# A change to a kernel

A Trainium2 kernel in raw Bass. Each change is traced through the code before it is run; then its result is given, and at the end why.

## The inputs

From the reference program:

~~~python
kernel_name = 'mk_gnn_resnorm_d2_gnn_r8_3d6af7'
~~~

The reference program's inputs, by name, type and shape:

~~~text
x: float32 [12500, 128]
src: int32 [400000]
dst: int32 [400000]
edge_attr_64: float32 [400000, 64]
L0_gnn_eps: float32 [1]
L0_gnn_W1: float32 [128, 128]
L0_gnn_b1: float32 [128]
L0_gnn_W2: float32 [128, 128]
L0_gnn_b2: float32 [128]
L1_gnn_W1: float32 [320, 128]
L1_gnn_b1: float32 [128]
L1_gnn_ln_g: float32 [128]
L1_gnn_ln_b: float32 [128]
L1_gnn_W2: float32 [128, 128]
L1_gnn_b2: float32 [128]
L1_gnn_gate_w: float32 [64, 1]
L1_gnn_gate_b: float32 [1]
L1_gnn_W_ih: float32 [384, 128]
L1_gnn_b_ih: float32 [384]
L1_gnn_W_hh: float32 [384, 128]
L1_gnn_b_hh: float32 [384]
~~~

## The kernel

This version passes the check below. Parts that the changes do not touch are left out, as marked.

~~~python
import concourse.bass as bass
from concourse import mybir
from contextlib import ExitStack
F32 = mybir.dt.float32
I32 = mybir.dt.int32
ALU = mybir.AluOpType
ACT = mybir.ActivationFunctionType
AX = mybir.AxisListType
P = 128
J = 5
G = P * J
W = 32
U = 4
WIDE = 256
LN_EPS = 1e-5
def kernel_body(nc, x, src, dst, edge_attr_64, L0_gnn_eps, L0_gnn_W1, L0_gnn_b1, L0_gnn_W2, L0_gnn_b2,
                    L1_gnn_W1, L1_gnn_b1, L1_gnn_ln_g, L1_gnn_ln_b, L1_gnn_W2, L1_gnn_b2, L1_gnn_gate_w,
                    L1_gnn_gate_b, L1_gnn_W_ih, L1_gnn_b_ih, L1_gnn_W_hh, L1_gnn_b_hh, out):
# ... lines 19 to 36 stand in the diff
    src_v = src.rearrange("(t p j) -> t p j", p=P, j=J)
    dst_v = dst.rearrange("(t p j) -> t p j", p=P, j=J)
    ef_v = edge_attr_64.rearrange("(t p j) d -> t p j d", p=P, j=J)
    with ExitStack() as ctx:
        def sb(name, shape, dt=F32):
            return ctx.enter_context(nc.sbuf_tensor(name, shape, dt))
        def ps(name, shape):
# ... lines 44 to 58 stand in the diff
        drel = sb("drel", [P, U, J])
        rings = sb("rings", [P, U * J * D + U * J * C])
        Gx = rings[:, 0:U * J * D].rearrange("p (u j d) -> p u j d", u=U, j=J)
        Ce = rings[:, U * J * D:].rearrange("p (u j c) -> p u j c", u=U, j=J)
        CTx = sb("CTx", [P, 2 * J * P])
        CT = CTx[0:C, :].rearrange("c (s e) -> c s e", s=2)
# ... lines 65 to 77 left out
        Sg = sb("Sg", [P, 2, J, W])
        msg = sb("msg", [P, 2, J, M])
# ... lines 80 to 87 stand in the diff
        b1c = sb("b1c", [P, 1])
# ... lines 89 to 96 left out
        lnb_c = sb("lnb_c", [P, 1])
# ... lines 98 to 139 stand in the diff
                s[name] = sem(name)
            return s[name]
        class Step:
            def __init__(self, static, i=None):
                self.static, self.i = static, i
            def back(self, lag):
                return Step(self.static - lag, self.i)
# ... lines 147 to 153 left out
            def lap(self):
                return self.static // U if self.i is None else self.i + self.static // U
            def since(self, first):
                return self.i is not None or self.static >= first
            def within(self, count):
                return self.i is not None or 0 <= self.static < count
        def turns(eng, count, lag, body, top=None, peel=2 * U):
# ... lines 161 to 171 left out
        def settled(eng):
            eng.sem_inc(S("settled"), 1)
# ... lines 174 to 176 left out
        def bases(eng, regs, t):
            eng.load(regs, base_i[0:1, bass.ds(t.t + OFF, U)])
# ... lines 179 to 186 stand in the diff
            @property
            def rows(self):
                return N - (NT - 1) * R if self.last else R
        def due(t, lag):
            b = t.back(lag)
            if b.slot or (b.i is None and not 0 <= b.lap < NT):
                return None
            return Tile(b.lap, b.i is None and b.lap == 0, b.i is None and b.lap == NT - 1)
        def tiles(eng, body):
            body(Tile(0, True, False))
# ... lines 197 to 210 stand in the diff
            return v.rearrange("(a d) -> a d", a=1)
# ... lines 212 to 231 left out
        def _(sp):
# ... lines 233 to 240 left out
            def load_group(layer, t):
                if t.since(U):
                    sp.wait_ge(S(f"gathered{layer}_{t.slot}"), t.lap * (16 * J))
                sp.dma_start(idx[:, t.slot, :], src_v[t.t, :, :]).then_inc(S(f"idx{layer}_{t.slot}"), 16)
                if t.since(U):
                    sp.wait_ge(S(f"onehot{layer}"), t.t - (U - 1))
                sp.dma_start(dsti[:, t.slot, :], dst_v[t.t, :, :]).then_inc(S(f"dst{layer}_{t.slot}"), 16)
# ... lines 248 to 271 left out
            with sp.Else():
# ... lines 273 to 276 left out
                def body(q):
                    load_x(q, xa, "xa_loaded", "x_turned")
                    load_x(q, xr, "xr_loaded", "z_made")
                    store_x1(q)
                    store_pq(q)
# ... lines 282 to 329 stand in the diff
            pool.iota(share_i[:, :], pattern=[[R // U, T]], base=0, channel_multiplier=0).then_inc(S("iota_made"), 1)
            pool.memset(ones[:, :], 1.0).then_inc(S("ones_made"), 1)
            pool.wait_ge(S("ones_made"), 1)
            pool.affine_select(out=ident[:, :], in_=ones[:, :], compare_op=ALU.is_equal, fill=0.0, base=0,
                               pattern=[[1, P]], channel_multiplier=-1).then_inc(S("ident_made"), 1)
            general = flag(pool)
            def gather(to, table, index, name):
                settled(pool)
                for j in range(J):
                    pool.indirect_dma_start(to[:, j, :], None, table,
                                            bass.IndirectOffsetOnAxis(ap=index[:, j:j + 1], axis=0)).then_inc(S(name), 16)
# ... lines 341 to 344 left out
                    def body(t, _):
                        pool.wait_ge(S(f"idx{layer}_{t.slot}"), (t.lap + 1) * 16)
                        if t.since(U):
                            pool.wait_ge(S("h_added" if layer else "sums_made0"), t.t - (U - 1))
                        gather(Gx[:, t.slot], table, idx[:, t.slot], f"gathered{layer}_{t.slot}")
# ... lines 350 to 357 left out
        def _(pe):
# ... lines 359 to 362 left out
            for a in range(0, T, 512):
                n = min(512, T - a)
                mm = pe.matmul(cp[:, a:a + n], ones[0:1, :], base_f[0:1, a:a + n], start=True, stop=True)
            mm.then_inc(S("base_spread"), 1)
            pe.wait_ge(S("consts"), 16 * len(consts))
            for a in range(2):
                for k in range(3):
                    mm = pe.transpose(hp[a][:, k * P:(k + 1) * P], Wg[:, a, k, :], ident[:, :])
# ... lines 371 to 373 left out
            def window_sums(layer, t):
# ... lines 375 to 379 left out
                for j in range(J):
                    if layer:
                        mm = pe.matmul(up[0:W, 0:M], Sg[:, t.slot % 2, j, :], msg[:, t.slot % 2, j, :],
# ... lines 383 to 444 left out
            with pe.Else():
                with pe.Fori(0, T) as t:
                    with pe.Fori(0, NW) as w:
                        pe.wait_ge(S("g_gathered0"), (t + 1) * (16 * J))
                        pe.wait_ge(S("g_wide0"), t * NW + w + 1)
                        for j in range(J):
                            mm = pe.matmul(cp[:, 0:WIDE], Gx[:, 0, j, :], wide[:, j, :], start=(j == 0), stop=(j == J - 1))
                        mm.then_inc(S("g_sums0"), 1)
                pe.wait_ge(S("g_summed0"), T + 1)
                def body(q):
                    turn_x(q)
                    hidden(q)
                    mlp(q)
                    turn_x1(q)
# ... lines 459 to 472 stand in the diff
                    if c.within(T):
                        pe.wait_ge(S("tile_copied"), c.t + 1)
                        pe.wait_ge(S(f"win_{c.slot}"), (c.lap + 1) * 16)
                        if c.since(2):
                            pe.wait_ge(S("h_added"), c.t - 1)
                            pe.wait_ge(S("ge_made"), c.t - 1)
                        for j in range(J):
# ... lines 480 to 502 stand in the diff
                            pe.matmul(cp[:, 0:WIDE], msg[:, 0, j, 0:D], wide[:, j, :], start=(j == 0), stop=(j == J - 1))
# ... lines 504 to 536 stand in the diff
            def copy_sums(layer, t):
                act.wait_ge(S(f"sums_made{layer}"), t.t + 1)
                if t.since(1):
                    act.wait_ge(S(f"sums_turned{layer}"), t.t)
                n = M if layer else D
                act.activation(Us[:, 0:n], up[0:W, 0:n], ACT.Copy).then_inc(S(f"sums_copied{layer}"), 1)
# ... lines 543 to 566 left out
            with act.Else():
                def body(q):
                    relu(q)
# ... lines 570 to 578 stand in the diff
                                       hp[k][:, HS[lo]:HS[lo] + (hi - lo) * (D + 1)].rearrange("p (j f) -> p j f", f=D + 1)[:, :, D:D + 1],
                                       ACT.Exp, scale=-1.0, bias=gbias[:, 1:2])
                a.then_inc(S(name), 1)
            def guess(k, sums, logs, name, n):
                for j in range(J):
                    a = act.activation(sq[:, j, :], h[:, k, j, :], ACT.Square, accum_out=ss[:, k, j:j + 1])
                a.then_inc(S(sums), 1)
                act.wait_ge(S(sums), n)
# ... lines 587 to 592 stand in the diff
                    b, c = t.back(1), t.back(3)
                    if c.within(T):
                        act.wait_ge(S("h_made"), c.t + 1)
                        if c.since(2):
                            act.wait_ge(S("msg_made"), c.t - 1)
# ... lines 598 to 653 stand in the diff
            v.tensor_reduce(fl[0:FR, 1:2], relv, AX.XY, ALU.min).then_inc(S("rel"), 1)
            v.wait_ge(S("rel"), 2)
            v.tensor_scalar(fl[0:FR, 3:4], fl[0:FR, 0:1], float(-(W - 1)), None, ALU.add).then_inc(S("rel"), 1)
            v.wait_ge(S("rel"), 3)
            v.scalar_tensor_tensor(fl[0:FR, 2:3], fl[0:FR, 1:2], -1.0, fl[0:FR, 3:4], ALU.mult, ALU.max).then_inc(S("range_rows"), 1)
            v.wait_ge(S("base_loaded"), 16)
            v.tensor_copy(base_f[:, :], base_i[0:1, OFF:OFF + T]).then_inc(S("base_float"), 1)
            v.wait_ge(S("range_row"), 1)
            v.wait_ge(S("iota_made"), 2)
            v.tensor_copy(share[:, :], share_i[:, :]).then_inc(S("rel"), 1)
# ... lines 664 to 683 left out
            def step(ins):
                steps[0] += 1
                ins.then_inc(S("tables"), 1)
            def after():
                v.wait_ge(S("tables"), steps[0])
# ... lines 689 to 729 left out
                    v.wait_ge(S("tile_turned" if layer else "sums_made0"), t.t - (U - 1))
# ... lines 731 to 810 left out
            regs = [v.alloc_register(f"dve_base{k}") for k in range(U)]
# ... lines 812 to 829 left out
            with v.Else():
# ... lines 831 to 836 left out
                def body(q):
                    y(q)
                    z(q)
                    x1_rows(q)
                    pq_rows(q)
# ... lines 842 to 873 stand in the diff
                v.tensor_scalar(g1[:, k, :], ge[:, k, :], 1.0, None, ALU.add).then_inc(S(name), 1)
            def newton_b(k, name):
                v.tensor_tensor(rc[:, k, :], ra[:, k, :], rb[:, k, :], ALU.mult)
                v.reciprocal(gate[:, k, :], g1[:, k, :]).then_inc(S(name), 1)
            def newton_c(k, name):
                v.scalar_tensor_tensor(r1[:, k, :], rc[:, k, :], 1.5, r0[:, k, :], ALU.add, ALU.mult).then_inc(S(name), 1)
# ... lines 880 to 886 stand in the diff
                lo, hi = ((0, 3), (3, J))[part]
# ... lines 888 to 895 stand in the diff
                    if d.within(T):
                        k = d.slot % 2
                        v.wait_ge(S("r0_made"), d.t + 1)
                        newton_a(k, "newton_a")
                    if c.within(T):
                        v.wait_ge(S("h_made"), c.t + 1)
                        v.wait_ge(S("ge_made"), c.t + 1)
                        v.wait_ge(S(f"gathered1_{c.slot}"), (c.lap + 1) * (16 * J))
                        if c.since(2):
                            v.wait_ge(S("scaled"), c.t - 1)
                        add_rows(hp[c.slot % 2], c.slot % 2, Gx[:, c.slot], 0)
                    if d.within(T):
                        v.wait_ge(S("newton_a"), d.t + 1)
# ... lines 909 to 914 stand in the diff
                        if d.since(2):
# ... lines 916 to 1001 stand in the diff
def kernel(**inputs):
# ... lines 1003 to 1016 left out
~~~

## The check

Each version is built for the chip and then run in the instruction-level simulator with its race detector on. The run must end, and the outputs must be finite and agree with the reference within bounds. A version can fail by a data race, a semaphore race, a deadlock, NaN or inf, wrong values, a read of memory that it has not written, or a refusal by the build. The simulator fills memory that was never written with NaN and refuses most reads of bytes that still belong to an earlier tile.

## Change 1, to the kernel above

~~~diff
--- before.py
+++ after.py
@@ -19,18 +19,16 @@
     N, D = x.shape
     E, ED = edge_attr_64.shape
     T = E // G
-    NB = -(-N // P)
-    NC = NB // 2
     R = N * U // T
     NT = -(-N // R)
-    NW = -(-NB * P // WIDE)
-    NPAD = NW * WIDE
+    NW = -(-N // WIDE)
+    NPAD = max(NW * WIDE, NT * R)
     C = ED + W
     M = D + 1
     FR, FG = 125, T // 125
     OFF = 1
     SLACK = 5
-    assert D == P and T * G == E and FR * FG == T and NB % 2 == 0 and R * T == N * U and R <= P
+    assert D == P and T * G == E and FR * FG == T and R * T == N * U and R <= P and N - 1 + W <= NT * R
     X1D = nc.dram_tensor("x1_rows", [NT * R, D], F32, kind="Internal").ap()
     PD = nc.dram_tensor("P_rows", [NT * R, D], F32, kind="Internal").ap()
     QD = nc.dram_tensor("Q_rows", [NT * R, D], F32, kind="Internal").ap()
@@ -44,15 +42,12 @@
             return ctx.enter_context(nc.psum_tensor(name, shape, F32))
         def sem(name):
             return ctx.enter_context(nc.semaphore(name))
-        aggT = sb("aggT", [P, max(NPAD, NT * R)])
+        aggT = sb("aggT", [P, NPAD])
         gsum = sb("gsum", [1, NPAD])
-        nodes = sb("nodes", [P, max(NB, 98), D])
+        scratch = sb("scratch", [P, 12256])
         base_bc = sb("base_bc", [P, T])
         base_i = sb("base_i", [1, T + OFF], I32)
-        mean = sb("mean", [P, NB])
-        rstd = sb("rstd", [P, NB])
-        rtmp = sb("rtmp", [P, NB])
-        rvar = sb("rvar", [P, NB])
+        rtmp = sb("rtmp", [1, 4])
         idx = sb("idx", [P, U, J], I32)
         idx2 = sb("idx2", [P, J], I32)
         dsti = sb("dsti", [P, U, J], I32)
@@ -80,8 +75,7 @@
         Us = sb("Us", [W, M])
         ident = sb("ident", [P, P])
         ones = sb("ones", [P, P])
-        nodes_flat = nodes[:, :, :].rearrange("p b d -> p (b d)")
-        iota_i = nodes_flat[:, 12000:12000 + WIDE].bitcast(I32)
+        iota_i = scratch[:, 12000:12000 + WIDE].bitcast(I32)
         iota = sb("iota", [P, WIDE])
         W1 = sb("W1", [P, D])
         W2 = sb("W2", [P, D])
@@ -98,42 +92,41 @@
         V2 = sb("V2", [P, D])
         b2row = sb("b2row", [1, 2, D])
         gbias = sb("gbias", [P, 2])
-        Wg = nodes_flat[:, 8000:8000 + 6 * D].rearrange("p (a c d) -> p a c d", a=2, c=3)
+        Wg = scratch[:, 8000:8000 + 6 * D].rearrange("p (a c d) -> p a c d", a=2, c=3)
         WgT = sb("WgT", [P, 2, 3 * D])
-        bi = nodes_flat[:, 9000:9000 + 3 * D]
-        bh = nodes_flat[:, 10000:10000 + 3 * D]
-        b1bc = nodes_flat[:, 6000:6000 + D]
-        b_bc = nodes_flat[:, 6200:6200 + D]
-        Wab = nodes_flat[:, 6400:6400 + 2 * D].rearrange("p (a d) -> p a d", a=2)
-        base_f = nodes_flat[0:1, 7000:7000 + T]
-        share_i = nodes_flat[0:1, 11000:11000 + T].bitcast(I32)
-        share = nodes_flat[0:1, 3300:3300 + T]
+        bi = scratch[:, 9000:9000 + 3 * D]
+        bh = scratch[:, 10000:10000 + 3 * D]
+        b1bc = scratch[:, 6000:6000 + D]
+        b_bc = scratch[:, 6200:6200 + D]
+        Wab = scratch[:, 6400:6400 + 2 * D].rearrange("p (a d) -> p a d", a=2)
+        base_f = scratch[0:1, 7000:7000 + T]
+        share_i = scratch[0:1, 11000:11000 + T].bitcast(I32)
+        share = scratch[0:1, 3300:3300 + T]
         gb = sb("gb", [P, 4 * D])
         fl = sb("fl", [P, 4])
         fl_i = sb("fl_i", [1, 2], I32)
         epsc = sb("epsc", [P, 1])
         zeros = sb("zeros", [P, R])
-        xb = Gx[:, :, 0:2, :]
-        xm = CTx[:, 0:8 * P].rearrange("p (s a n) -> p s a n", s=2, a=2)
-        gin = rings[:, 0:2048].rearrange("p (s a f) -> p s a f", s=2, a=2)
-        rz = rings[:, 2048:3072].rearrange("p (s a f) -> p s a f", s=2, a=2)
         wide = rings[:, 2 * J * D:2 * J * D + J * WIDE].rearrange("p (j w) -> p j w", j=J)
         assert J * WIDE <= 2 * J * D
-        bn = rings[:, 3100:3100 + NB * 6].rearrange("p (b k) -> p b k", k=6)
-        assert 3100 + NB * 6 <= 3712
-        x1s = rings[:, 3712:3712 + 4 * D].rearrange("p (s a d) -> p s a d", s=2, a=2)
         h_flat = h[:, :, :, :].rearrange("p s j d -> p (s j d)")
         xa, xr, zt, x1t = (h_flat[0:R, k * D:(k + 1) * D] for k in range(4))
         yT, hT, x1T = (h_flat[:, 4 * D + k * R:4 * D + (k + 1) * R] for k in range(3))
         PQ = h_flat[0:R, 6 * D:8 * D]
         st = h_flat[0:R, 8 * D:8 * D + 16]
         assert 3 * R <= 2 * D
-        nn = h_flat[:, 0:4 * D].rearrange("p (s a d) -> p s a d", s=2, a=2)
-        dd = h_flat[:, 4 * D:8 * D].rearrange("p (s a d) -> p s a d", s=2, a=2)
+        xa1, xr1, nn, t1, zd, z2t, ot = (scratch[0:R, k * D:(k + 1) * D] for k in range(7))
+        rz = scratch[0:R, 7 * D:9 * D]
+        xm = scratch[:, 9 * D:9 * D + 2 * R]
+        sq1 = scratch[0:R, 11 * D:11 * D + 16]
         hp = [ps(f"hp{i}", [P, 1024]) for i in range(2)]
         cp = ps("cp", [P, 1024])
         up = ps("up", [P, 512])
         vp = ps("vp", [P, 512])
+        xm_ps = up[:, 3 * P:3 * P + 2 * R] if 3 * P + 2 * R <= 512 else up[:, 512 - 2 * R:512]
+        assert 512 - 2 * R >= M and (J - 4) * P + 2 * D <= 512 and 2 * W + 2 * D <= 512
+        rz_ps = cp[0:R, J * P:J * P + 2 * D]
+        n_ps = vp[0:R, 2 * W:2 * W + 2 * D]
         s = {}
         def S(name):
             if name not in s:
@@ -179,8 +172,6 @@
             return [eng.snap(r, min_val=0, max_val=N - 1) for r in regs]
         def one_base(eng, t):
             return eng.value_load(base_i[0:1, t.t + OFF:t.t + OFF + 1], min_val=0, max_val=N - 1)
-        def blocks(t):
-            return bass.ds(t.t * 2, 2)
         class Tile:
             def __init__(self, n, first, last):
                 self.n, self.first, self.last = n, first, last
@@ -197,14 +188,12 @@
             with eng.Fori(1, NT - 1) as n:
                 body(Tile(n, False, False))
             body(Tile(NT - 1, False, True))
-        def cols(t):
-            return bass.ds(t.t * (2 * P), 2 * P)
         def hslots(k):
             return [512 * (j // 3) + (D + 1) * (j % 3) for j in range(J)]
         Y0 = (U - 1) + 4 + SLACK
-        LAG0, LAG1 = Y0 + 7, 8
-        PEEL0 = -(-LAG0 // U) * U
-        NPEEL = 4
+        Y1 = Y0 + 4
+        LAG0, LAG1 = Y0 + 6, Y1 + 10
+        PEEL0, PEEL1 = -(-LAG0 // U) * U, -(-LAG1 // U) * U
         HS = hslots(0)
         consts = []
         def row(v):
@@ -282,48 +271,46 @@
                 tiles(sp, body)
             sp.wait_ge(S("x1_stored"), 16 * NT)
             sp.wait_ge(S("pq_stored"), 32 * NT)
-            XB = 7
-            assert NB % XB == 0 and XB <= 2 * U
-            def load_x1(k):
-                n = NB // XB
-                sp.dma_start(nodes[:, k * n:(k + 1) * n, :],
-                             X1D[k * n * P:(k + 1) * n * P, :].rearrange("(b p) d -> p b d", p=P)).then_inc(S("x1_back"), 16)
+            def load_x1(q, to, name, used):
+                if not q.first:
+                    sp.wait_ge(S(used), q.n)
+                sp.dma_start(to, X1D[bass.ds(q.n * R, R), :]).then_inc(S(name), 16)
+            def store_out(q):
+                sp.wait_ge(S("out_made"), q.n + 1)
+                sp.dma_start(out[bass.ds(q.n * R, q.rows), :], ot[0:q.rows, :]).then_inc(S("out_stored"), 16)
             with sp.If(general == 0):
                 def body(t, base):
-                    if not t.within(T):
-                        return
-                    load_group(1, t)
-                    if t.since(U):
-                        sp.wait_ge(S("tile_turned"), t.t - (U - 1))
-                    sp.dma_start(Ce[:, t.slot, :, 0:ED], ef_v[t.t, :, :, :]).then_inc(S(f"ef_{t.slot}"), 16)
-                    if t.since(U):
-                        sp.wait_ge(S("h_made"), t.t - (U - 1))
-                    if base is None:
-                        base = one_base(sp, t)
-                    sp.dma_start(rhs[ED:C, t.slot, 0:D], QD[bass.ds(base, W), :]).then_inc(S(f"win_{t.slot}"), 16)
-                    if t.i is None and t.static < XB:
-                        load_x1(t.static)
+                    if t.within(T):
+                        load_group(1, t)
+                        if t.since(U):
+                            sp.wait_ge(S("tile_turned"), t.t - (U - 1))
+                        sp.dma_start(Ce[:, t.slot, :, 0:ED], ef_v[t.t, :, :, :]).then_inc(S(f"ef_{t.slot}"), 16)
+                        if t.since(U):
+                            sp.wait_ge(S("h_made"), t.t - (U - 1))
+                        if base is None:
+                            base = one_base(sp, t)
+                        sp.dma_start(rhs[ED:C, t.slot, 0:D], QD[bass.ds(base, W), :]).then_inc(S(f"win_{t.slot}"), 16)
+                    if due(t, Y1 - 2):
+                        load_x1(due(t, Y1 - 2), xa1, "xa1_loaded", "xm_mm")
+                    if due(t, Y1 + 4):
+                        load_x1(due(t, Y1 + 4), xr1, "xr1_loaded", "z2_made")
+                    if due(t, Y1 + 10):
+                        store_out(due(t, Y1 + 10))
                 regs = [sp.alloc_register(f"sp_base{k}") for k in range(U)]
-                turns(sp, T, 0, body, top=lambda t: bases(sp, regs, t))
+                turns(sp, T, LAG1, body, top=lambda t: bases(sp, regs, t), peel=PEEL1)
             with sp.Else():
-                for k in range(XB):
-                    load_x1(k)
                 with sp.Fori(0, T) as t:
                     sp.wait_ge(S("g_summed1"), t + 1)
                     sp.dma_start(idx[:, 0, :], src_v[t, :, :]).then_inc(S("g_idx1"), 16)
                     sp.dma_start(dsti[:, 0, :], dst_v[t, :, :]).then_inc(S("g_idx1"), 16)
                     sp.dma_start(idx2[:, :], dst_v[t, :, :]).then_inc(S("g_idx1"), 16)
                     sp.dma_start(Ce[:, 3, :, 0:ED], ef_v[t, :, :, :]).then_inc(S("g_idx1"), 16)
-            def body(t, _):
-                sp.wait_ge(S("out_made"), t.t + 1)
-                last = t.i is None and t.static == NC - 1
-                for a in range(2):
-                    n = min(P, N - (NC - 1) * 2 * P - a * P) if last else P
-                    sp.dma_start(out[bass.ds(t.t * (2 * P) + a * P, n), :],
-                                 xb[0:n, t.slot, a, :]).then_inc(S(f"stored_{t.slot}"), 16)
-            turns(sp, NC, 0, body, peel=NPEEL)
-            for k in range(U):
-                sp.wait_ge(S(f"stored_{k}"), 32 * len(range(k, NC, U)))
+                def body(q):
+                    load_x1(q, xa1, "xa1_loaded", "xm_mm")
+                    load_x1(q, xr1, "xr1_loaded", "z2_made")
+                    store_out(q)
+                tiles(sp, body)
+            sp.wait_ge(S("out_stored"), 16 * NT)
         @block.gpsimd
         def _(pool):
             pool.iota(iota_i[:, :], pattern=[[1, WIDE]], base=0, channel_multiplier=0).then_inc(S("iota_made"), 1)
@@ -459,14 +446,47 @@
                     pq(q)
                 tiles(pe, body)
             pe.wait_ge(S("pq_made"), NT)
+            def mix(q):
+                pe.wait_ge(S("xa1_loaded"), (q.n + 1) * 16)
+                if not q.first:
+                    pe.wait_ge(S("xm_copied"), q.n)
+                settled(pe)
+                pe.transpose(xm_ps[:, 0:R], xa1, ident[0:R, 0:R])
+                at = bass.ds(q.n * R, R)
+                pe.matmul(xm_ps[:, R:2 * R], V2[:, :], aggT[:, at], start=True, stop=False)
+                pe.matmul(xm_ps[:, R:2 * R], b2row[0:1, 1, :], gsum[0:1, at], start=False, stop=True).then_inc(S("xm_mm"), 1)
+            def gru_rz(q):
+                pe.wait_ge(S("xm_copied"), q.n + 1)
+                if not q.first:
+                    pe.wait_ge(S("rz_clamped"), q.n)
+                settled(pe)
+                pe.matmul(rz_ps, ones[0:1, 0:R], gb[0:1, 0:2 * D], start=True, stop=False)
+                pe.matmul(rz_ps, xm[:, R:2 * R], WgT[:, 0, 0:2 * D], start=False, stop=False)
+                pe.matmul(rz_ps, xm[:, 0:R], WgT[:, 1, 0:2 * D], start=False, stop=True).then_inc(S("rz_mm"), 1)
+            def gru_n(q):
+                pe.wait_ge(S("xm_copied"), q.n + 1)
+                if not q.first:
+                    pe.wait_ge(S("n_in"), q.n)
+                settled(pe)
+                for k, a in ((0, R), (1, 0)):
+                    to = n_ps[:, k * D:(k + 1) * D]
+                    pe.matmul(to, ones[0:1, 0:R], gb[0:1, (2 + k) * D:(3 + k) * D], start=True, stop=False)
+                    mm = pe.matmul(to, xm[:, a:a + R], WgT[:, k, 2 * D:3 * D], start=False, stop=True)
+                mm.then_inc(S("n_mm"), 1)
             with pe.If(general == 0):
                 def body(t, _):
                     b, c = t.back(1), t.back(2)
+                    if due(t, Y1 + 2):
+                        if b.within(T + 1):
+                            pe.wait_ge(S("tile_copied"), b.t)
+                        gru_rz(due(t, Y1 + 2))
                     if b.within(T):
                         pe.wait_ge(S("onehot1"), b.t + 1)
                         pe.wait_ge(S(f"ef_{b.slot}"), (b.lap + 1) * 16)
                         if b.since(1):
                             pe.wait_ge(S("tile_copied"), b.t)
+                        if due(t, Y1 + 3):
+                            pe.wait_ge(S("rz_clamped"), due(t, Y1 + 3).n + 1)
                         for j in range(J):
                             mm = pe.transpose(cp[0:C, j * P:(j + 1) * P], Ce[:, b.slot, j, :], ident[:, :])
                         mm.then_inc(S("tile_turned"), 1)
@@ -480,23 +500,36 @@
                             mm = pe.matmul(hp[c.slot % 2][:, HS[j]:HS[j] + D + 1], CT[:, c.slot % 2, j * P:(j + 1) * P],
                                            rhs[:, c.slot, :], start=True, stop=True)
                         mm.then_inc(S("h_made"), 1)
+                    if due(t, Y1 + 4):
+                        pe.wait_ge(S("n_in"), due(t, Y1 + 4).n + 1)
                     if t.back(6).within(T):
                         turn_sums(1, t.back(6))
+                    if due(t, Y1 + 3):
+                        if t.back(7).within(T):
+                            pe.wait_ge(S("added1"), t.back(7).t + 1)
+                        gru_n(due(t, Y1 + 3))
+                    if due(t, Y1 + 1):
+                        pe.wait_ge(S("xm_copied"), due(t, Y1 + 1).n + 1)
+                    if due(t, Y1):
+                        pe.wait_ge(S("added1"), t.t - 7 if t.i is not None else min(t.static - 7, T))
+                        if t.back(6).within(T):
+                            pe.wait_ge(S("sums_copied1"), t.back(6).t + 1)
+                        mix(due(t, Y1))
                     if t.back(5).within(T):
                         window_sums(1, t.back(5))
-                turns(pe, T, LAG1, body)
+                turns(pe, T, LAG1, body, peel=PEEL1)
             with pe.Else():
                 with pe.Fori(0, T) as t:
                     pe.wait_ge(S("g_idx1"), (t + 1) * 64)
                     settled(pe)
                     for j in range(J):
                         mm = pe.transpose(cp[0:ED, j * P:(j + 1) * P], Ce[:, 3, j, 0:ED], ident[:, :])
-                    mm.then_inc(S("g_turned"), 1)
-                    pe.wait_ge(S("g_copied"), t + 1)
+                    mm.then_inc(S("tile_turned"), 1)
+                    pe.wait_ge(S("tile_copied"), t + 1)
                     for j in range(J):
                         mm = pe.matmul(hp[0][:, HS[j]:HS[j] + D + 1], CT[0:ED, 0, j * P:(j + 1) * P],
                                        rhs[0:ED, 0, :], start=True, stop=True)
-                    mm.then_inc(S("g_h_made"), 1)
+                    mm.then_inc(S("h_made"), 1)
                     with pe.Fori(0, NW) as w:
                         pe.wait_ge(S("g_wide1"), t * NW + w + 1)
                         for j in range(J):
@@ -504,33 +537,12 @@
                         for j in range(J):
                             mm = pe.matmul(cp[0:1, 512:512 + WIDE], msg[:, 0, j, D:M], wide[:, j, :], start=(j == 0), stop=(j == J - 1))
                         mm.then_inc(S("g_sums1"), 1)
-            pe.wait_ge(S("layer1_summed"), 1)
-            def body(t, _):
-                if t.within(NC):
-                    if t.since(2):
-                        pe.wait_ge(S("xm_copied"), t.t - 1)
-                    pe.wait_ge(S("x1_placed"), t.t + 1)
-                    o = 512 * (t.slot % 2)
-                    for a in range(2):
-                        pe.transpose(cp[:, o + a * P:o + (a + 1) * P], x1s[:, t.slot % 2, a, :], ident[:, :])
-                    pe.matmul(cp[:, o + 2 * P:o + 4 * P], V2[:, :], aggT[:, cols(t)], start=True, stop=False)
-                    pe.matmul(cp[:, o + 2 * P:o + 4 * P], b2row[0:1, 1, :], gsum[0:1, cols(t)],
-                              start=False, stop=True).then_inc(S("xm_mm"), 1)
-                b = t.back(1)
-                if b.within(NC):
-                    pe.wait_ge(S("xm_copied"), b.t + 1)
-                    if b.since(2):
-                        pe.wait_ge(S("gin_made"), b.t - 1)
-                    for a in range(2):
-                        to = hp[b.slot % 2][:, 512 * a:512 * (a + 1)]
-                        x1T = xm[:, b.slot % 2, 0, a * P:(a + 1) * P]
-                        mT = xm[:, b.slot % 2, 1, a * P:(a + 1) * P]
-                        pe.matmul(to[:, 0:2 * D], mT, WgT[:, 0, 0:2 * D], start=True, stop=False)
-                        pe.matmul(to[:, 0:2 * D], x1T, WgT[:, 1, 0:2 * D], start=False, stop=True)
-                        pe.matmul(to[:, 2 * D:3 * D], mT, WgT[:, 0, 2 * D:3 * D], start=True, stop=True)
-                        mm = pe.matmul(to[:, 3 * D:4 * D], x1T, WgT[:, 1, 2 * D:3 * D], start=True, stop=True)
-                    mm.then_inc(S("gru_mm"), 1)
-            turns(pe, NC, 2, body, peel=NPEEL)
+                pe.wait_ge(S("g_summed1"), T + 1)
+                def body(q):
+                    mix(q)
+                    gru_rz(q)
+                    gru_n(q)
+                tiles(pe, body)
         @block.scalar
         def _(act):
             general = flag(act)
@@ -570,9 +582,6 @@
                     root(q)
                     copy_x1T(q)
                 tiles(act, body)
-            def std(n):
-                act.wait_ge(S("var_made"), n)
-                act.activation(rtmp[:, :], rvar[:, :], ACT.Sqrt).then_inc(S("std_made"), 1)
             def gate_exp(k, name):
                 for lo, hi in ((0, 3), (3, J)):
                     a = act.activation(ge[:, k, lo:hi].unsqueeze(2),
@@ -587,6 +596,26 @@
                 act.activation(lnv[:, k, :], ss[:, k, :], ACT.Ln, scale=1.0 / D, bias=epsc[:, 0:1]).then_inc(S(logs), 1)
                 act.wait_ge(S(logs), n)
                 act.activation(r0[:, k, :], lnv[:, k, :], ACT.Exp, scale=-0.5).then_inc(S(name), 1)
+            def copy_xm(q):
+                act.wait_ge(S("xm_mm"), q.n + 1)
+                if not q.first:
+                    act.wait_ge(S("rz_mm"), q.n)
+                    act.wait_ge(S("n_mm"), q.n)
+                act.activation(xm, xm_ps, ACT.Copy).then_inc(S("xm_copied"), 1)
+            def rz_exp(q):
+                act.wait_ge(S("rz_clamped"), q.n + 1)
+                act.activation(rz, rz, ACT.Exp, scale=-1.0).then_inc(S("rz_exp"), 1)
+                yield
+            def n_exp(q):
+                act.wait_ge(S("n_clamped"), q.n + 1)
+                act.activation(nn, nn, ACT.Exp, scale=2.0).then_inc(S("n_exp"), 1)
+                yield
+            def guess_out(q):
+                act.wait_ge(S("var_z2"), q.n + 1)
+                act.activation(sq1[:, 9:10], sq1[:, 8:9], ACT.Ln).then_inc(S("z2_log"), 1)
+                yield
+                act.wait_ge(S("z2_log"), q.n + 1)
+                act.activation(sq1[:, 10:11], sq1[:, 9:10], ACT.Exp, scale=-0.5).then_inc(S("z2_guess"), 1)
             act.preload_act_table_set("natural_log_exp_and_others")
             with act.If(general == 0):
                 def body(t, _):
@@ -598,56 +627,50 @@
                         gate_exp(c.slot % 2, "ge_made")
                     if t.back(6).within(T):
                         copy_sums(1, t.back(6))
+                    if due(t, Y1 + 1):
+                        if t.back(6).within(T):
+                            act.wait_ge(S("sums_made1"), t.back(6).t + 1)
+                        copy_xm(due(t, Y1 + 1))
                     if b.within(T):
                         act.wait_ge(S("tile_turned"), b.t + 1)
                         if b.since(2):
                             act.wait_ge(S("h_made"), b.t - 1)
                         act.activation(CT[:, b.slot % 2, :], cp[0:C, 0:J * P], ACT.Copy).then_inc(S("tile_copied"), 1)
+                    part = iter(())
+                    if due(t, Y1 + 3):
+                        part = rz_exp(due(t, Y1 + 3))
+                    if due(t, Y1 + 5):
+                        part = n_exp(due(t, Y1 + 5))
+                    if due(t, Y1 + 8):
+                        part = guess_out(due(t, Y1 + 8))
+                    next(part, None)
                     if c.within(T):
                         act.wait_ge(S("h_added"), c.t + 1)
                         if c.since(1):
                             act.wait_ge(S("squares"), c.t)
                         guess(c.slot % 2, "squares", "logs", "r0_made", c.t + 1)
-                turns(act, T, LAG1, body)
+                    for _ in part:
+                        pass
+                turns(act, T, LAG1, body, peel=PEEL1)
             with act.Else():
                 with act.Fori(0, T) as t:
-                    act.wait_ge(S("g_turned"), t + 1)
-                    act.activation(CT[0:ED, 0, :], cp[0:ED, 0:J * P], ACT.Copy).then_inc(S("g_copied"), 1)
-                    act.wait_ge(S("g_h_made"), t + 1)
-                    gate_exp(0, "g_ge_made")
-                    act.wait_ge(S("g_h_added"), t + 1)
-                    guess(0, "g_squares", "g_logs", "g_r0_made", t + 1)
-            act.wait_ge(S("layer1_summed"), 1)
-            act.wait_ge(S("x1_back"), 16 * (7))
-            def body(t, _):
-                if t.within(NC):
-                    k = t.slot % 2
-                    if t.since(2):
-                        act.wait_ge(S("xm_mm"), t.t - 1)
-                    act.activation(x1s[:, k], nodes[:, blocks(t), :], ACT.Copy).then_inc(S("x1_placed"), 1)
-                    act.wait_ge(S("xm_mm"), t.t + 1)
-                    if t.since(2):
-                        act.wait_ge(S("gru_mm"), t.t - 1)
-                    act.activation(xm[:, k], cp[:, 512 * k:512 * (k + 1)].rearrange("p (a n) -> p a n", a=2), ACT.Copy).then_inc(S("xm_copied"), 1)
-                b = t.back(2)
-                if b.within(NC):
-                    k = b.slot % 2
-                    act.wait_ge(S("gin_made"), b.t + 1)
-                    if b.since(2):
-                        act.wait_ge(S("z2_made"), b.t - 1)
-                    act.activation(rz[:, k], gin[:, k, :, 0:2 * D], ACT.Sigmoid).then_inc(S("rz_made"), 1)
-                c = t.back(3)
-                if c.within(NC):
-                    k = c.slot % 2
-                    act.wait_ge(S("n_in"), c.t + 1)
-                    act.activation(nn[:, k], nn[:, k], ACT.Tanh).then_inc(S("n_made"), 1)
-            turns(act, NC, 4, body, peel=NPEEL)
-            std(1)
+                    act.wait_ge(S("tile_turned"), t + 1)
+                    act.activation(CT[0:ED, 0, :], cp[0:ED, 0:J * P], ACT.Copy).then_inc(S("tile_copied"), 1)
+                    act.wait_ge(S("h_made"), t + 1)
+                    gate_exp(0, "ge_made")
+                    act.wait_ge(S("h_added"), t + 1)
+                    guess(0, "squares", "logs", "r0_made", t + 1)
+                def body(q):
+                    copy_xm(q)
+                    for part in (rz_exp, n_exp, guess_out):
+                        for _ in part(q):
+                            pass
+                tiles(act, body)
         @block.vector
         def _(v):
             v.wait_ge(S("dst_all"), 16)
             allv = aggT[0:FR, 0:FG * G].bitcast(I32).rearrange("p (g f) -> p g f", f=G)
-            relv = nodes[:, :, :].rearrange("p b d -> p (b d)")[0:FR, 0:FG * G].rearrange("p (g f) -> p g f", f=G)
+            relv = scratch[0:FR, 0:FG * G].rearrange("p (g f) -> p g f", f=G)
             v.tensor_tensor(relv, allv, allv[:, :, 0:1].to_broadcast([FR, FG, G]), ALU.subtract).then_inc(S("rel"), 1)
             v.wait_ge(S("rel"), 1)
             v.tensor_reduce(fl[0:FR, 0:1], relv, AX.XY, ALU.max)
@@ -842,32 +865,6 @@
                 tiles(v, body)
             v.wait_ge(S("sums_cleared"), NT)
             v.wait_ge(S("pq_stored"), 32 * NT)
-            def rows_stats(t, made):
-                v.wait_ge(S(made), t.t + 1)
-                settled(v)
-                for a in range(2):
-                    b = v.bn_stats(bn[:, bass.ds(t.t * 2 + a, 1), :], nodes[:, bass.ds(t.t * 2 + a, 1), :])
-                b.then_inc(S(made + "_stats"), 1)
-            def all_rstd(n, made):
-                v.wait_ge(S(made + "_stats"), NC)
-                v.tensor_tensor(mean[:, :], bn[:, :, 1], bn[:, :, 4], ALU.add)
-                v.tensor_tensor(rtmp[:, :], bn[:, :, 1], bn[:, :, 4], ALU.subtract)
-                step(v.tensor_tensor(rvar[:, :], bn[:, :, 2], bn[:, :, 5], ALU.add))
-                after()
-                v.tensor_scalar(mean[:, :], mean[:, :], 0.5, None, ALU.mult)
-                v.scalar_tensor_tensor(rstd[:, :], rtmp[:, :], 0.25, rtmp[:, :], ALU.mult, ALU.mult)
-                step(v.tensor_scalar(rvar[:, :], rvar[:, :], 1.0 / D, LN_EPS, ALU.mult, ALU.add))
-                after()
-                v.tensor_tensor(rvar[:, :], rvar[:, :], rstd[:, :], ALU.add).then_inc(S("var_made"), 1)
-                v.wait_ge(S("std_made"), n)
-                step(v.reciprocal(rstd[:, :], rtmp[:, :]))
-                after()
-                step(v.tensor_tensor(rtmp[:, :], rstd[:, :], rstd[:, :], ALU.mult))
-                after()
-                step(v.scalar_tensor_tensor(rtmp[:, :], rtmp[:, :], -0.5, rvar[:, :], ALU.mult, ALU.mult))
-                after()
-                step(v.scalar_tensor_tensor(rstd[:, :], rtmp[:, :], 1.5, rstd[:, :], ALU.add, ALU.mult))
-                after()
             def newton_a(k, name):
                 v.tensor_tensor(ra[:, k, :], r0[:, k, :], r0[:, k, :], ALU.mult)
                 v.tensor_scalar(rb[:, k, :], ss[:, k, :], -0.5 / D, -0.5 * LN_EPS, ALU.mult, ALU.add)
@@ -880,7 +877,9 @@
             def scaled(k, name):
                 for j in range(J):
                     a = v.scalar_tensor_tensor(msg[:, k, j, 0:D], h[:, k, j, :], r1[:, k, j:j + 1], g_bc[:, :], ALU.mult, ALU.mult)
-                a.then_inc(S(name), 1)
+                    if j == J - 1:
+                        a.then_inc(S(name), 1)
+                    yield
             def clipped(k, name):
                 v.tensor_tensor(msg[:, k, :, 0:D], msg[:, k, :, 0:D], nb_bc[:, None, :].to_broadcast([P, J, D]), ALU.max).then_inc(S(name), 1)
             def add_rows(to, k, rows, part):
@@ -888,8 +887,86 @@
                 return v.tensor_tensor(h[:, k, lo:hi, :],
                                        to[:, HS[lo]:HS[lo] + (hi - lo) * (D + 1)].rearrange("p (j f) -> p j f", f=D + 1)[:, :, 0:D],
                                        rows[:, lo:hi, :], ALU.add)
+            def clamp_rz(q):
+                v.wait_ge(S("rz_mm"), q.n + 1)
+                if not q.first:
+                    v.wait_ge(S("z2_made"), q.n)
+                v.tensor_scalar(rz, rz_ps, -80.0, None, ALU.max).then_inc(S("rz_clamped"), 1)
+            def n_rows(q):
+                v.wait_ge(S("rz_exp"), q.n + 1)
+                v.tensor_scalar(rz, rz, 1.0, None, ALU.add).then_inc(S("rz_plus"), 1)
+                yield
+                v.wait_ge(S("rz_plus"), q.n + 1)
+                v.reciprocal(rz, rz).then_inc(S("rz_made"), 1)
+                yield
+                v.wait_ge(S("n_mm"), q.n + 1)
+                v.wait_ge(S("rz_made"), q.n + 1)
+                if not q.first:
+                    v.wait_ge(S("t1_made"), q.n)
+                v.tensor_tensor(nn, rz[:, 0:D], n_ps[:, D:2 * D], ALU.mult).then_inc(S("rh"), 1)
+                yield
+                v.wait_ge(S("rh"), q.n + 1)
+                v.tensor_tensor(nn, nn, n_ps[:, 0:D], ALU.add).then_inc(S("n_in"), 1)
+                yield
+                v.wait_ge(S("n_in"), q.n + 1)
+                v.tensor_scalar(nn, nn, 40.0, None, ALU.min).then_inc(S("n_clamped"), 1)
+            def z2_rows(q):
+                v.wait_ge(S("n_exp"), q.n + 1)
+                v.tensor_scalar(nn, nn, 1.0, None, ALU.add).then_inc(S("n_plus"), 1)
+                yield
+                v.wait_ge(S("n_plus"), q.n + 1)
+                v.reciprocal(nn, nn).then_inc(S("n_made"), 1)
+                yield
+                v.wait_ge(S("n_made"), q.n + 1)
+                v.wait_ge(S("xr1_loaded"), (q.n + 1) * 16)
+                v.scalar_tensor_tensor(t1, nn, 2.0, xr1, ALU.mult, ALU.add).then_inc(S("t1_made"), 1)
+                yield
+                v.wait_ge(S("t1_made"), q.n + 1)
+                v.scalar_tensor_tensor(zd, t1, -1.0, rz[:, D:2 * D], ALU.add, ALU.mult)
+                v.scalar_tensor_tensor(z2t, xr1, 2.0, t1, ALU.mult, ALU.subtract).then_inc(S("zd_made"), 1)
+                yield
+                v.wait_ge(S("zd_made"), q.n + 1)
+                v.scalar_tensor_tensor(z2t, z2t, 1.0, zd, ALU.add, ALU.add).then_inc(S("z2_made"), 1)
+                yield
+                v.wait_ge(S("z2_made"), q.n + 1)
+                settled(v)
+                v.bn_stats(sq1[:, 0:6], z2t).then_inc(S("z2_stats"), 1)
+                yield
+                v.wait_ge(S("z2_stats"), q.n + 1)
+                v.tensor_tensor(sq1[:, 6:7], sq1[:, 1:2], sq1[:, 4:5], ALU.add)
+                v.tensor_tensor(sq1[:, 7:8], sq1[:, 1:2], sq1[:, 4:5], ALU.subtract)
+                v.tensor_tensor(sq1[:, 8:9], sq1[:, 2:3], sq1[:, 5:6], ALU.add).then_inc(S("z2_sums"), 1)
+                yield
+                v.wait_ge(S("z2_sums"), q.n + 1)
+                v.tensor_scalar(sq1[:, 6:7], sq1[:, 6:7], 0.5, None, ALU.mult)
+                v.scalar_tensor_tensor(sq1[:, 7:8], sq1[:, 7:8], 0.25, sq1[:, 7:8], ALU.mult, ALU.mult)
+                v.tensor_scalar(sq1[:, 8:9], sq1[:, 8:9], 1.0 / D, LN_EPS, ALU.mult, ALU.add).then_inc(S("z2_mean"), 1)
+                yield
+                v.wait_ge(S("z2_mean"), q.n + 1)
+                v.tensor_tensor(sq1[:, 8:9], sq1[:, 8:9], sq1[:, 7:8], ALU.add).then_inc(S("var_z2"), 1)
+            def out_rows(q):
+                v.wait_ge(S("z2_guess"), q.n + 1)
+                v.tensor_tensor(sq1[:, 11:12], sq1[:, 10:11], sq1[:, 10:11], ALU.mult).then_inc(S("z2_inv2"), 1)
+                yield
+                v.wait_ge(S("z2_inv2"), q.n + 1)
+                v.scalar_tensor_tensor(sq1[:, 12:13], sq1[:, 11:12], -0.5, sq1[:, 8:9], ALU.mult, ALU.mult).then_inc(S("z2_newton"), 1)
+                yield
+                v.wait_ge(S("z2_newton"), q.n + 1)
+                v.scalar_tensor_tensor(sq1[:, 13:14], sq1[:, 12:13], 1.5, sq1[:, 10:11], ALU.add, ALU.mult).then_inc(S("z2_rstd"), 1)
+                yield
+                v.wait_ge(S("z2_rstd"), q.n + 1)
+                if not q.first:
+                    v.wait_ge(S("out_stored"), q.n * 16)
+                v.tensor_scalar(ot, z2t, sq1[:, 6:7], sq1[:, 13:14], ALU.subtract, ALU.mult).then_inc(S("out_made"), 1)
             with v.If(general == 0):
                 def body(t, base):
+                    part = iter(())
+                    if due(t, Y1 + 4):
+                        part = n_rows(due(t, Y1 + 4))
+                    if due(t, Y1 + 6):
+                        part = z2_rows(due(t, Y1 + 6))
+                    if due(t, Y1 + 9):
+                        part = out_rows(due(t, Y1 + 9))
                     d, c, e = t.back(4), t.back(3), t.back(7)
                     first = onehot(1, t) if t.within(T) else iter(())
                     next(first, None)
@@ -909,6 +986,7 @@
                         newton_b(k, "newton_b")
                     if c.within(T):
                         add_rows(hp[c.slot % 2], c.slot % 2, Gx[:, c.slot], 1).then_inc(S("h_added"), 1)
+                    next(part, None)
                     if d.within(T):
                         v.wait_ge(S("newton_b"), d.t + 1)
                         newton_c(k, "newton_c")
@@ -916,86 +994,57 @@
                             v.wait_ge(S("sums_made1"), d.t - 1)
                         v.tensor_tensor(Sg[:, k], Ce[:, d.slot, :, ED:C], gate[:, k, :, None].to_broadcast([P, J, W]),
                                         ALU.mult).then_inc(S("Sg_made"), 1)
+                    next(part, None)
                     for _ in first:
                         pass
+                    next(part, None)
                     if d.within(T):
                         v.wait_ge(S("newton_c"), d.t + 1)
-                        scaled(k, "scaled")
+                        for _ in scaled(k, "scaled"):
+                            next(part, None)
                     if e.within(T):
                         add(1, e, base)
+                    for _ in part:
+                        pass
+                    if due(t, Y1 + 2):
+                        if t.back(1).within(T):
+                            v.wait_ge(S("tile_copied"), t.t)
+                        clamp_rz(due(t, Y1 + 2))
                     if d.within(T):
                         v.wait_ge(S("scaled"), d.t + 1)
                         clipped(k, "msg_made")
-                turns(v, T, LAG1, body, top=lambda t: bases(v, regs, t.back(7)))
-                v.wait_ge(S("added1"), T)
+                turns(v, T, LAG1, body, top=lambda t: bases(v, regs, t.back(7)), peel=PEEL1)
             with v.Else():
                 v.memset(fl[:, 0:1], 0.0).then_inc(S("g_summed1"), 1)
                 with v.Fori(0, T) as t:
-                    v.wait_ge(S("g_h_made"), t + 1)
-                    v.wait_ge(S("g_ge_made"), t + 1)
+                    v.wait_ge(S("h_made"), t + 1)
+                    v.wait_ge(S("ge_made"), t + 1)
                     v.wait_ge(S("g_gathered1"), (t + 1) * (32 * J))
                     v.wait_ge(S("g_summed1"), t + 1)
                     add_rows(hp[0], 0, Gx[:, 0], 0)
                     add_rows(hp[0], 0, Gx[:, 0], 1).then_inc(S("g_rows"), 1)
                     v.wait_ge(S("g_rows"), t + 1)
-                    v.tensor_tensor(h[:, 0], h[:, 0], Gx[:, 1], ALU.add).then_inc(S("g_h_added"), 1)
-                    v.wait_ge(S("g_r0_made"), t + 1)
-                    newton_a(0, "g_newton_a")
-                    v.wait_ge(S("g_newton_a"), t + 1)
-                    newton_b(0, "g_newton_b")
-                    v.wait_ge(S("g_newton_b"), t + 1)
-                    newton_c(0, "g_newton_c")
-                    v.wait_ge(S("g_newton_c"), t + 1)
-                    scaled(0, "g_scaled")
-                    v.wait_ge(S("g_scaled"), t + 1)
-                    clipped(0, "g_msg_made")
-                    v.wait_ge(S("g_msg_made"), t + 1)
+                    v.tensor_tensor(h[:, 0], h[:, 0], Gx[:, 1], ALU.add).then_inc(S("h_added"), 1)
+                    v.wait_ge(S("r0_made"), t + 1)
+                    newton_a(0, "newton_a")
+                    v.wait_ge(S("newton_a"), t + 1)
+                    newton_b(0, "newton_b")
+                    v.wait_ge(S("newton_b"), t + 1)
+                    newton_c(0, "newton_c")
+                    v.wait_ge(S("newton_c"), t + 1)
+                    for _ in scaled(0, "scaled"):
+                        pass
+                    v.wait_ge(S("scaled"), t + 1)
+                    clipped(0, "msg_made")
+                    v.wait_ge(S("msg_made"), t + 1)
                     add_wide(1, t)
                 v.wait_ge(S("g_summed1"), T + 1)
-            v.memset(fl[:, 0:1], 0.0).then_inc(S("layer1_summed"), 1)
-            v.wait_ge(S("layer1_summed"), 1)
-            def body(t, _):
-                b = t.back(1)
-                if b.within(NC):
-                    k = b.slot % 2
-                    v.wait_ge(S("gru_mm"), b.t + 1)
-                    if b.since(2):
-                        v.wait_ge(S("rz_made"), b.t - 1)
-                        v.wait_ge(S("n_in"), b.t - 1)
-                    v.tensor_tensor(gin[:, k], hp[k][:, :].rearrange("p (a f) -> p a f", a=2),
-                                    gb[:, None, :].to_broadcast([P, 2, 4 * D]), ALU.add).then_inc(S("gin_made"), 1)
-                c = t.back(2)
-                if c.within(NC):
-                    k = c.slot % 2
-                    v.wait_ge(S("rz_made"), c.t + 1)
-                    if c.since(2):
-                        v.wait_ge(S("z2_made"), c.t - 1)
-                    v.tensor_tensor(nn[:, k], rz[:, k, :, 0:D], gin[:, k, :, 3 * D:4 * D], ALU.mult).then_inc(S("rh"), 1)
-                d = t.back(3)
-                if d.within(NC):
-                    kd = d.slot % 2
-                    v.wait_ge(S("n_made"), d.t + 1)
-                    v.tensor_tensor(dd[:, kd], nodes[:, blocks(d), :], nn[:, kd], ALU.subtract).then_inc(S("d1"), 1)
-                if c.within(NC):
-                    v.wait_ge(S("rh"), c.t + 1)
-                    v.tensor_tensor(nn[:, k], nn[:, k], gin[:, k, :, 2 * D:3 * D], ALU.add).then_inc(S("n_in"), 1)
-                if d.within(NC):
-                    v.wait_ge(S("d1"), d.t + 1)
-                    v.tensor_tensor(dd[:, kd], dd[:, kd], rz[:, kd, :, D:2 * D], ALU.mult).then_inc(S("d2"), 1)
-                    v.tensor_tensor(nn[:, kd], nn[:, kd], nodes[:, blocks(d), :], ALU.add).then_inc(S("d3"), 1)
-                    v.wait_ge(S("d3"), d.t + 1)
-                    v.tensor_tensor(nodes[:, blocks(d), :], nn[:, kd], dd[:, kd], ALU.add).then_inc(S("z2_made"), 1)
-                    rows_stats(d, "z2_made")
-            turns(v, NC, 4, body, peel=NPEEL)
-            all_rstd(1, "z2_made")
-            def body(t, _):
-                if t.since(U):
-                    v.wait_ge(S(f"stored_{t.slot}"), t.lap * 32)
-                for a in range(2):
-                    b = bass.ds(t.t * 2 + a, 1)
-                    o = v.tensor_scalar(xb[:, t.slot, a:a + 1, :], nodes[:, b, :], mean[:, b], rstd[:, b], ALU.subtract, ALU.mult)
-                o.then_inc(S("out_made"), 1)
-            turns(v, NC, 0, body, peel=NPEEL)
+                def body(q):
+                    clamp_rz(q)
+                    for part in (n_rows, z2_rows, out_rows):
+                        for _ in part(q):
+                            pass
+                tiles(v, body)
 _INS = ['x', 'src', 'dst', 'edge_attr_64', 'L0_gnn_eps', 'L0_gnn_W1', 'L0_gnn_b1', 'L0_gnn_W2', 'L0_gnn_b2',
         'L1_gnn_W1', 'L1_gnn_b1', 'L1_gnn_ln_g', 'L1_gnn_ln_b', 'L1_gnn_W2', 'L1_gnn_b2', 'L1_gnn_gate_w',
         'L1_gnn_gate_b', 'L1_gnn_W_ih', 'L1_gnn_b_ih', 'L1_gnn_W_hh', 'L1_gnn_b_hh']
~~~

### Trace

1. The diff in order.
 - Constants: `NB`, `NC` go, `NPAD = max(NW*WIDE, NT*R)`.
 - Buffers: `nodes` becomes `scratch` [P,12256]; `mean/rstd/rvar` go, `rtmp` is [1,4]; `xa1..ot, rz, xm, sq1` are views of `scratch`; `xm_ps`, `rz_ps`, `n_ps` are placed in banks of `up`, `cp`, `vp`.
 - Lags: `LAG0` Y0+7 to Y0+6, `Y1=Y0+4`, `LAG1=Y1+10`, `PEEL1`.
 - sp: `load_x1` and `store_out` per tile.
 - PE: `mix`, `gru_rz`, `gru_n` and waits between them.
 - ACT: `copy_xm`, `rz_exp`, `n_exp`, `guess_out`.
 - DVE: `clamp_rz`, `n_rows`, `z2_rows`, `out_rows`, `scaled` as a generator.
 - Else branches lose the `g_` prefix on many semaphores; the old final phase is removed.

2. Sizes. The asserts `3*R <= 2*D`, `relv` ending before 3300 and the old NB multiple of 7 fit N=12500, T=625, R=80, NT=157 (an inference). Then NW=49 and NPAD=12560; N-1+W=12531 is at most 12560; the last tile has 20 rows. `xm_ps` is up[:,352:512], clear of M=129. `rz_ps` is cp[640:896], inside the second bank, beside transpose j=4 at 512:640. `n_ps` is vp[64:320]. No matmul crosses a bank. SBUF shrinks.

3. Scratch. Views end at 11*128+16=1424. Earlier users there are only `relv`, finished before layer 0; the other printed views start at 3300 or later. Each new view is written before it is read: xa1 and xr1 by DMA, rz by the clamp, nn by `rh`, sq1[0:6] by bn_stats. `gsum` grows by 16 columns, which `mix` reads for tile 156; its clearing is in a left-out line.

4. Lags. Y0=12, Y1=16, LAG1=26, PEEL1=28. Tile n is due at step 4n+lag. Tile 0 is stored at step 26, inside the peel; tile 156 at 650=T-1+26, the last turn. A first trip at i=0 gives lap 1 for lag 26, so `first=False` is right. For layer 0 the largest lag is in left-out lines; PEEL0 stays 20.

5. Bank `up`. Could `mix` at PE step 4n+16 meet ACT's `copy_sums`? It waits `sums_copied1` at least 4n+11, the tile summed one step earlier. It then writes, and `window_sums` of tile 4n+11 follows on PE. ACT's `copy_xm` at 4n+17 waits for `sums_made1` 4n+12 and `xm_mm`; PE waits `xm_copied` n+1 before the window sums of step 4n+17. In the tail, mix(154) is at step 632, after the last window sum at 629 and with `added1` at least 625, which follows the copy. Closed.

6. Bank 1 of `cp`. `gru_rz` at 4n+18 waits `tile_copied` at least 4n+17, so tile 4n+16 has been read. PE then transposes tile 4n+17. ACT copies it, and DVE's clamp waits `tile_copied` at least 4n+18 besides `rz_mm`. PE's next transposes, at 4n+19, wait `rz_clamped` n+1. At step 626 (n=152), b=625 is inside T+1 and the wait is for 625. No two engines meet.

7. Bank `vp`. At PE step 4n+19 turn_sums(4n+13) writes, then `gru_n` waits `added1` 4n+13, which covers only tiles through 4n+12. Can DVE's add of tile 4n+13 read while `gru_n` writes? That add sits in DVE step 4n+20, after three `next(part)` calls; the third is `rh`, which waits `n_mm` n+1. So the read comes after the write, in the tail too, since the three calls are unconditional. PE's turn_sums at 4n+20 waits `n_in`, the last read of `n_ps`. Closed by that issue position.

8. Accumulation groups. The Trainium skill's PSUM page says a start clears the bits of the whole bank in the quadrants it writes, and not the data. On PE every group is closed before the next opens: in `gru_n`, k=0 ends before k=1 starts; in `mix`, the transpose accumulates nothing and its data survives.

9. Deadlock. sp at 4n+14 waits `xm_mm` n, from PE step 4n+12, whose groups are loaded. At 4n+20 it waits `z2_made` n, from DVE 4n+18. At 4n+26 it waits `out_made`, from DVE 4n+25, needing groups only through 4n+25. `out_rows` waits the store issued at sp step 4n+22. PE 4n+20 waits `n_in` of DVE 4n+20, which before that point needs h_made of PE 4n+19, ge_made at the head of ACT 4n+20 and r0_made of ACT 4n+19; none needs the rest of PE 4n+20. PE 4n+19 waits `rz_clamped`, which needs ACT's copy in step 4n+18, fed by PE 4n+18. No cycle.

10. Reuse of single buffers. `xm` waits `rz_mm` and `n_mm`; `rz` waits `z2_made` n, whose last op (DVE 4n+18) is issued before the clamp of the same step. `nn` waits `t1_made`; `ot` waits `out_stored`. `z2t` is read at 4n+25 and rewritten at 4n+26 on the same engine, after its wait for the next tile's `t1_made`, which is issued behind that read. ACT rewrites sq1[9:11] only after a later `var_z2`, issued behind DVE's reads. `xa1_loaded` and `xr1_loaded` each have one transfer in flight, since the next load waits on the consumer. The parts fall on distinct steps mod 4 (DVE 0,2,1; ACT 3,1,0), so none is overwritten.

11. When are aggregate columns final? `mix` waits `added1` at least 4n+9, tiles through 4n+8: the last of the lap, 4n+3, plus SLACK 5. This is the margin that Y0=(U-1)+4+SLACK expresses for layer 0.

12. Arithmetic. n=1-2q with q=1/(e^{2a}+1); t1=2q+x; zd=(t1-1)z; 2x-t1+1+zd = x+n+z(x-n), the old result. Clamps at -80 and 40 keep exp near 5.5e34. Gate order r, z, i_n, h_n matches `gb` and `WgT`. bn_stats mean and variance match the removed code, and one Newton step refines the ln/exp guess.

13. Legality. DVE ops take one PSUM input; K=1 matmuls use partition 0; fp32 outputs go to PSUM. The Else branch runs the pieces in sequence after `g_summed1` T+1, and shared names are incremented in one branch only. `gb` is now read by PE; its writer is left out, but layer-1 waits on DVE's later work would order it.

14. The forecast is a pass. The riskiest access is `gru_n` writing `vp` beside the DVE add, closed by `v.wait_ge(S("n_mm"), q.n + 1)` before the add. What remains is unseen: layer 0's largest lag, `gsum`'s clearing, and hidden uses of removed names.

Verdict before the run: it passes the check (chance of passing: 77 in 100).

### Result

The version passed the check.

## Why change 1 passed

A near version deadlocked:

~~~text
DeadlockException: Deadlock detected!
simulate(): machine quiescent with 6 timeline(s) still parked — deadlock:
  Core 0: PE waits for DVE, DVE waits for PE.
  The program has branches, so an instruction said to be still to come may never run.
  Core 0: PE is stuck at I-3085 (EventSemaphore, just before kernel.py:380): n_in (Sem196) is 1 and must be >= 2. DVE I-8138 (TensorTensor, kernel.py:909) would add 1, but comes 584 instructions after I-7084, where DVE is stuck; 2 more instructions would add to it.
[cut]
~~~

From that version to this one:

~~~diff
--- before.py
+++ after.py
@@ -193,5 +193,5 @@
         Y0 = (U - 1) + 4 + SLACK
         Y1 = Y0 + 4
-        LAG0, LAG1 = Y0 + 6, Y1 + 9
+        LAG0, LAG1 = Y0 + 6, Y1 + 10
         PEEL0, PEEL1 = -(-LAG0 // U) * U, -(-LAG1 // U) * U
         HS = hslots(0)
@@ -295,6 +295,6 @@
                     if due(t, Y1 + 4):
                         load_x1(due(t, Y1 + 4), xr1, "xr1_loaded", "z2_made")
-                    if due(t, Y1 + 9):
-                        store_out(due(t, Y1 + 9))
+                    if due(t, Y1 + 10):
+                        store_out(due(t, Y1 + 10))
                 regs = [sp.alloc_register(f"sp_base{k}") for k in range(U)]
                 turns(sp, T, LAG1, body, top=lambda t: bases(sp, regs, t), peel=PEEL1)
@@ -642,6 +642,6 @@
                     if due(t, Y1 + 5):
                         part = n_exp(due(t, Y1 + 5))
-                    if due(t, Y1 + 7):
-                        part = guess_out(due(t, Y1 + 7))
+                    if due(t, Y1 + 8):
+                        part = guess_out(due(t, Y1 + 8))
                     next(part, None)
                     if c.within(T):
@@ -966,6 +966,6 @@
                     if due(t, Y1 + 6):
                         part = z2_rows(due(t, Y1 + 6))
-                    if due(t, Y1 + 8):
-                        part = out_rows(due(t, Y1 + 8))
+                    if due(t, Y1 + 9):
+                        part = out_rows(due(t, Y1 + 9))
                     d, c, e = t.back(4), t.back(3), t.back(7)
                     first = onehot(1, t) if t.within(T) else iter(())
@@ -1005,10 +1005,10 @@
                     if e.within(T):
                         add(1, e, base)
+                    for _ in part:
+                        pass
                     if due(t, Y1 + 2):
                         if t.back(1).within(T):
                             v.wait_ge(S("tile_copied"), t.t)
                         clamp_rz(due(t, Y1 + 2))
-                    for _ in part:
-                        pass
                     if d.within(T):
                         v.wait_ge(S("scaled"), d.t + 1)
~~~

The fragile place is the single `part` variable: a later `if due(...)` overwrites an earlier one. `due` fires when its lag is congruent to the step mod 4. The lags here are Y1+4, Y1+6, Y1+9 on DVE and Y1+3, Y1+5, Y1+8 on ACT, all distinct mod 4. `part = out_rows(due(t, Y1 + 9))` therefore never displaces `n_rows`.

In the near version `out_rows` was at Y1+8, congruent with Y1+4. At step 24 `out_rows(0)` replaced `n_rows(1)`, and every later `n_rows` of that branch was lost too. Only tile 0 had raised `n_in`, so PE found 1 and needed 2. The three instructions that could still add to it fit the `Else` branch's first, loop and last tile. DVE likely waits for the sums behind PE's wait; its wait is not printed. ACT had the same clash: `guess_out` at Y1+7 replaced `rz_exp` at Y1+3.

The moved `for _ in part` closes a second hang (not run). Once `d.within(T)` is false, only three pieces of `z2_rows` precede `clamp_rz`, whose wait for `z2_made` would then stand ahead of its own producer on DVE. The rule comes from the code: a replaced generator emits nothing, and a queue cannot pass its own wait.

On a chip. No chip run of this version is shown, and a pass in the simulator leaves that open.

The trace in hindsight. The forecast was right. Step 10 decided it: it recounted the residues "(DVE 0,2,1; ACT 3,1,0)" and concluded that no part is overwritten, which is exactly what the near version violated. The same step noted that the last `z2_rows` operation is issued before the clamp, which covers the tail. Step 9 followed the `n_in` wait of PE step 4n+20 to its producer. On step 12, the ScalarE page gives error figures for exp. Step 2 inferred N=12500 and T=625. Steps 3 and 4 left `gsum` clearing and layer 0's largest lag to unprinted lines, and step 13 guessed what orders the write of `gb`; the pass settles these for the simulator only.

To carry over. Where several pipeline stages share one generator variable, check that their lags differ modulo the stage period. Also check, in the drain where optional blocks vanish, that every producer is still issued before a wait on the same queue.
